# A change to a kernel

A Trainium2 kernel in raw Bass. Each change is traced through the code before it is run; then its result is given, and at the end why.

## The inputs

The reference program's inputs, by name, type and shape:

~~~text
x: float32 [8, 512, 256]
ctx_1024: float32 [8, 1024, 256]
g_xattn: float32 [1]
g_ffn: float32 [1]
L0_xattn_Wq: float32 [256, 512]
L0_xattn_Wk: float32 [256, 512]
L0_xattn_Wv: float32 [256, 512]
L0_xattn_Wo: float32 [512, 256]
L0_xattn_bo: float32 [256]
L0_ffn_router_weight: float32 [8, 256]
L0_ffn_ff_pre_act_weight: float32 [8, 1024, 256]
L0_ffn_gate_weight: float32 [8, 1024, 256]
L0_ffn_ff_post_act_weight: float32 [8, 256, 1024]
~~~

## The kernel

This version passes the check below. Parts that the changes do not touch are left out, as marked.

~~~python
from contextlib import ExitStack
import concourse.bass as bass
from concourse import mybir
from concourse.bass import ds
F32 = mybir.dt.float32
F32R = mybir.dt.float32r
BF16 = mybir.dt.bfloat16
I32 = mybir.dt.int32
U32 = mybir.dt.uint32
ALU = mybir.AluOpType
ACT = mybir.ActivationFunctionType
AX = mybir.AxisListType
P = 128
B, N, D = 8, 512, 256
# ... lines 15 to 17 left out
T = B * N
# ... lines 19 to 25 left out
E = 8
GROUPS = P // E
GT = T // GROUPS
FF = 1024
FC = FF // P
EPS = 1.1920929e-07
CAPACITY = (T * 2 * 5 + 4 * E - 1) // (4 * E)
WEIGHT_BITS = 30
CHUNK = 256
ST = CHUNK // P
WIDE = 384
WT = WIDE // P
LEAST_BLOCKS = 7
LEAST_CHUNKS = 4
EARLY = 3
LEAST_MORE = 2
MOST_CHUNKS = 2 * T // CHUNK + LEAST_CHUNKS * E
MOST_BLOCKS = ST * MOST_CHUNKS
PAD = LEAST_CHUNKS * CHUNK
PIECE = 512
PIECES = 3 * KC * FF // PIECE
PER_WEIGHT = PIECES // 3
BEHIND = 3
# ... lines 49 to 58 stand in the diff
    2: [("w", 1, 1)],
    3: [("k", 1, 1)],
    4: [("w", 1, 2), ("q", 1, 0)],
    6: [("w", 1, 3)],
    7: [("v", 1, 0)],
    8: [("v", 1, 1), ("k", 2, 0)],
    10: [("k", 2, 1)],
    12: [("h", 0, 0), ("v", 1, 2)],
    13: [("q", 2, 0)],
    14: [("v", 1, 3)],
    15: [("q", 3, 0)],
    16: [("h", 1, 0), ("w", 0, 0)],
    18: [("w", 0, 1)],
    19: [("l", 0, 0)],
    20: [("k", 3, 0), ("w", 0, 2)],
    21: [("k", 3, 1)],
    22: [("x", 0, 0), ("x", 1, 0)],
    23: [("v", 0, 0)],
    24: [("w", 0, 3), ("k", 0, 0)],
    27: [("q", 0, 0), ("r", 0, 0)],
    28: [("k", 0, 1), ("v", 0, 1)],
# ... lines 80 to 94 left out
LAST_JOBS = {u: [job for job in JOBS.get(u, []) if job not in LAST_STEPS_OF] +
# ... lines 96 to 101 left out
class Body:
    def __init__(self, b, prev, own, nxt, offset, before, table=JOBS):
        self.b, self.prev, self.own, self.nxt, self.before = b, prev, own, nxt, before
        self.offset = offset
        self.steps, place = [], offset
        for u in range(UNITS if own else END_STEPS if prev else len(START_JOBS)):
            mine = []
            if not own and not prev:
                self.steps.append([(START_JOBS[u], place)])
                place += 1
                continue
            if not prev:
                mine += FIRST_VALUES.get(u, [])
            if u % 4 in (1, 2) and (prev if u < 5 else own):
                mine.append(("o", ((u - 5) // 4 * 2 + u % 4 - 1) % (2 * H), 0))
            for job in table.get(u, []):
# ... lines 118 to 123 left out
                if wanted:
                    mine.append(job)
            self.steps.append([(job, place + i) for i, job in enumerate(mine)])
# ... lines 127 to 150 left out
MIDDLE.before = MIDDLE
# ... lines 152 to 159 left out
def build(nc, x, ctx_t, g_attn, g_ffn, wq, wk, wv, wo, bo, rw_t, w1_t, wg_t, w2_t, out):
    lists = nc.dram_tensor("lists", (E * ROWS, RW), F32, kind="Internal").ap()
    pads = nc.dram_tensor("pads", (N, RW), F32, kind="Internal").ap()
    weights_of = nc.dram_tensor("weights_of", (E * T + PAD, 1), F32, kind="Internal").ap()
    with ExitStack() as ctx:
        def sem(name):
            return ctx.enter_context(nc.semaphore(name))
        def tile(where, name, shape, dt=F32):
            return where.enter_context(nc.sbuf_tensor(name, shape, dt))
        ident = tile(ctx, "ident", [P, P])
        tanh_g = tile(ctx, "tanh_g", [P, 2])
        assigned = tile(ctx, "assigned", [P, E, T // P])
# ... lines 172 to 230 left out
        moe = ExitStack()
        def weight(name, dt=F32R):
            return tile(moe, name, [P, KC * FF], dt)
        w1_l0, wg_l0, w2_l0 = (weight(n) for n in ("w1_l0", "wg_l0", "w2_l0"))
        w1_h1, wg_h1 = (weight(n) for n in ("w1_h1", "wg_h1"))
        w1_raw, wg_raw = (weight(n, F32) for n in ("w1_raw", "wg_raw"))
        et_h = tile(moe, "et_h", [P, KC, WIDE], F32R)
        et_l = tile(moe, "et_l", [P, KC, WIDE], F32R)
        silu = tile(moe, "silu", [P, WIDE])
        tile(moe, "rest_of_q_l", [P, P])
        w2_raw = weight("w2_raw", F32)
        tile(moe, "kept_h_t", [P, KC, M // 2])
        e_rows = tile(moe, "e_rows", [P, WT, RW])
        early_weight = tile(moe, "early_weight", [P, EARLY, ST])
        early_token = tile(moe, "early_token", [P, EARLY, ST], U32)
        y_weight = tile(moe, "y_weight", [P, WT])
        next_token = tile(moe, "next_token", [P, WT])
        y_token = tile(moe, "y_token", [P, WT], U32)
        y_at = tile(moe, "y_at", [P, WT], U32)
        e_base = tile(moe, "e_base", [P, 1])
        threshold = tile(moe, "threshold", [P, 1], I32)
        candidate = tile(moe, "candidate", [P, 1], I32)
        raised = tile(moe, "raised", [P, 1], I32)
# ... lines 254 to 260 stand in the diff
        w1_h0, wg_h0, w2_h0 = (weight(n) for n in ("w1_h0", "wg_h0", "w2_h0"))
        w2_h1 = weight("w2_h1")
        w1_l1, wg_l1, w2_l1 = (weight(n) for n in ("w1_l1", "wg_l1", "w2_l1"))
        act_h = tile(moe, "act_h", [P, FC, WIDE], F32R)
        act_l = tile(moe, "act_l", [P, FC, WIDE], F32R)
        y = tile(moe, "y", [P, WT, D])
        y_early = tile(moe, "y_early", [P, EARLY, ST, D])
        zeros = tile(moe, "zeros", [P, 1, D])
        work = tile(moe, "work", [P, 5, GT])
        by_expert = tile(moe, "by_expert", [P, GT])
        act_f = tile(moe, "act_f", [P, 2, WIDE])
        w_raw = [w1_raw, wg_raw, w2_raw]
        w_h = [[w1_h0, wg_h0, w2_h0], [w1_h1, wg_h1, w2_h1]]
        w_l = [[w1_l0, wg_l0, w2_l0], [w1_l1, wg_l1, w2_l1]]
        moe.close()
        banks = ExitStack()
        scores = banks.enter_context(nc.psum_tensor("scores", [P, 2, M], F32))
        turned = banks.enter_context(nc.psum_tensor("turned", [P, KT, P], F32))
        ring = banks.enter_context(nc.psum_tensor("ring", [P, 2, 512], F32))
        banks.close()
        banks = ExitStack()
        ffn1 = banks.enter_context(nc.psum_tensor("ffn1", [P, 3, 512], F32))
# ... lines 283 to 327 left out
        search_seq = sem("search_seq")
# ... lines 329 to 337 left out
        fw_stored = sem("fw_stored")
        zeros_ready = sem("zeros_ready")
        lists_padded = sem("lists_padded")
        first_pads = sem("first_pads")
        w_loaded = [sem(f"w_loaded{i}") for i in range(3)]
        w_first_hi = sem("w_first_hi")
        w_hi = sem("w_hi")
        w_split = sem("w_split")
        rows_loaded = sem("rows_loaded")
        e_turned_done = sem("e_turned_done")
        et_hi = sem("et_hi")
        et_lo = sem("et_lo")
        et_more_hi = sem("et_more_hi")
        et_more_lo = sem("et_more_lo")
        ffn1_done = sem("ffn1_done")
        silu_done = sem("silu_done")
        act_done = sem("act_done")
        act_hi = sem("act_hi")
        act_lo = sem("act_lo")
        ffn2_done = sem("ffn2_done")
        y_done = [sem("y_done0"), sem("y_done1")]
# ... lines 359 to 364 stand in the diff
        token_copied = sem("token_copied")
        token_done = sem("token_done")
        base_done = sem("base_done")
        weight_here = sem("weight_here")
        added = sem("added")
        def alone(eng):
            eng.sem_inc(waited, 1)
        def wait_filled(eng, body, c):
            eng.wait_ge(filled, at(body.b, RING, c + 1))
        def wait_drained(eng, body, c):
            until(eng, drained[c % 2], at(body.b, RING // 2, c // 2 + 1))
        def wait_all_drained(eng, body, places):
            for bank in range(2):
                of_bank = [c for c in places if c % 2 == bank]
                if of_bank:
                    wait_drained(eng, body, max(of_bank))
        def first_raw(i):
            flat = x_sum[:, :, :].rearrange("p q d -> p (q d)")
            return ((wk, wk_h, wk_l, probs[:, 0, :]), (wq, wq_h, wq_l, probs[:, 1, :]),
                    (wv, wv_h, wv_l, flat))[i]
        def whole(t):
# ... lines 386 to 397 left out
        def closing(step, rows_of, up_part, down_part, early_end, search):
            def both(g, c):
# ... lines 400 to 411 left out
            for g in range(EARLY):
                for c in range(FC):
                    up_part(g, c)
                    down_part(g, c)
                    steps(*chain.get((g, c), ()))
# ... lines 417 to 422 left out
        def up_bank(c, i, blocks):
            if blocks == ST:
                return ffn1[:, c % 3, i * CHUNK:(i + 1) * CHUNK]
# ... lines 426 to 446 left out
        def _(sp):
# ... lines 448 to 538 left out
            def load_chunk(g):
# ... lines 540 to 542 left out
                load_rows(g * CHUNK, ST)
# ... lines 544 to 563 left out
            def expert(e):
                wides = sp.value_load(table[0:1, 4, ds(e, 1)], min_val=1, max_val=2)
                chunks = sp.value_load(table[0:1, 0, ds(e, 1)], min_val=1, max_val=T // CHUNK)
                before = sp.value_load(table[0:1, 1, ds(e, 1)], min_val=0, max_val=MOST_CHUNKS)
                with sp.Fori(0, wides) as j:
                    free = sp.snap(before + j + EARLY + 1)
                    row = sp.snap(e * ROWS + j * WIDE)
# ... lines 571 to 574 left out
                with sp.Fori(0, chunks) as j:
                    free = sp.snap(before + wides + j + EARLY + 1)
                    row = sp.snap(e * ROWS + wides * WIDE + j * CHUNK)
# ... lines 578 to 581 left out
            def rest_of_first():
                chunks = sp.value_load(table[0:1, 0, 0:1], min_val=LEAST_MORE,
                                       max_val=T // CHUNK)
                with sp.Fori(1, chunks) as j:
                    free = sp.snap(j + EARLY + 1)
                    row = sp.snap(j * CHUNK + EARLY * CHUNK)
# ... lines 588 to 598 left out
            total = sp.value_load(table[0:1, 3, 0:1], min_val=1, max_val=MOST_CHUNKS)
            free = sp.snap(total + EARLY + 1)
            blocks = sp.value_load(table[0:1, 3, 2:3], min_val=1, max_val=MOST_BLOCKS)
            all_added = sp.snap(blocks * 16 + 16 * ST)
# ... lines 603 to 611 left out
        def _(pool):
# ... lines 613 to 630 left out
            const(nc.gpsimd.iota(rows[:, :, D:D + 1], [[P, QT], [0, 1]], base=T + CHUNK,
# ... lines 632 to 654 left out
            def split_ctx(b, half):
# ... lines 656 to 658 left out
                nc.gpsimd.tensor_scalar(ctx_h[:, :, part], ctx_raw[:, :, :], 1.0, 1.0,
                                        ALU.mult, ALU.mult).then_inc(ctx_hi, 1)
# ... lines 661 to 668 left out
            def normalise(which, b, src, dst):
                pool.wait_ge(ln_ready[which], at(b, 1, 1))
                alone(pool)
                for q in range(QT):
                    nc.gpsimd.tensor_scalar(dst[:, q, 0:D], src[:, q, :],
                                            norm[:, which, 4, q:q + 1], norm[:, which, 5, q:q + 1],
                                            ALU.mult, ALU.add).then_inc(normed[which], 1)
# ... lines 676 to 694 left out
            def step(body, u):
                b = body.b
                if True:
                    if body is END and u == 0:
                        for n in (UNITS - 2, UNITS - 1):
# ... lines 700 to 702 left out
                            nc.gpsimd.tensor_scalar(probs[:, k, :], probs[:, k, :],
                                                    row_rec[:, k:k + 1], 1.0,
                                                    ALU.mult, ALU.mult).then_inc(scaled, 1)
                    elif u % 2 == 0 and (body.own if u > 0 else body.prev):
                        pool.wait_ge(rec_done, at(b, UNITS // 2, u // 2))
                        alone(pool)
                        for n in (u - 2, u - 1):
                            k = n % 4
                            nc.gpsimd.tensor_scalar(probs[:, k, :], probs[:, k, :],
                                                    row_rec[:, k:k + 1], 1.0,
                                                    ALU.mult, ALU.mult).then_inc(scaled, 1)
# ... lines 714 to 738 left out
                    if body.own and u == 14:
                        pool.wait_ge(sum_loaded, at(b, 16, 16))
                        pool.wait_ge(bias_done, 1)
                        nc.gpsimd.tensor_tensor(
                            x_sum[:, :, :], x_sum[:, :, :],
                            bias_o[:, :].unsqueeze(1).to_broadcast([P, QT, D]), ALU.add)\
# ... lines 745 to 763 left out
            for u in range(END_STEPS):
                step(END, u)
                if u == 9:
                    pool.wait_ge(zeros_ready, 1)
                    nc.gpsimd.dma_start(out[T:ROWS, :].rearrange("(q p) d -> p q d", p=P),
                                        zeros[:, :, :].to_broadcast([P, PAD // P, D]))\
                        .then_inc(added, 16)
                    nc.gpsimd.dma_start(weights_of[E * T:E * T + PAD, :]
# ... lines 772 to 780 left out
            nc.gpsimd.dma_start(weights_of[0:E * T, :].rearrange("(p k) o -> p (k o)", k=GT),
# ... lines 782 to 791 left out
            def scatter_add(n, blocks_before, blocks):
                pool.wait_ge(added, blocks_before * 16 + 16 * ST)
                for st in range(blocks):
# ... lines 795 to 797 left out
                    nc.gpsimd.indirect_dma_start(
                        out[:, :], bass.IndirectOffsetOnAxis(ap=y_token[:, st:st + 1], axis=0),
                        y[:, st, :], None, compute_op=ALU.add).then_inc(added, 16)
# ... lines 801 to 807 left out
            def add_early(g):
                pool.wait_ge(early_here, (g + 1) * ST * 16)
                for st in range(ST):
                    pool.wait_ge(y_done[st], g + 2)
                    nc.gpsimd.tensor_scalar(y_early[:, g, st, :], y_early[:, g, st, :],
                                            early_weight[:, g, st:st + 1], 1.0, ALU.mult, ALU.mult)\
                        .then_inc(early_scaled, 1)
                for st in range(ST):
                    pool.wait_ge(early_scaled, g * ST + st + 1)
                    nc.gpsimd.indirect_dma_start(
                        out[:, :], bass.IndirectOffsetOnAxis(ap=early_token[:, g, st:st + 1], axis=0),
                        y_early[:, g, st, :], None, compute_op=ALU.add).then_inc(early_added, 16)
            pool.wait_ge(table_done, 1)
            def first_expert():
                chunks = pool.value_load(table[0:1, 0, 0:1], min_val=LEAST_MORE,
                                         max_val=T // CHUNK)
                with pool.Fori(0, chunks) as j:
                    n = pool.snap(j + 0)
                    gather(n, ST)
                    scatter_add(n, pool.snap(j * ST), ST)
            def expert(e, early):
                wides = pool.value_load(table[0:1, 4, ds(e, 1)], min_val=1, max_val=2)
                chunks = pool.value_load(table[0:1, 0, ds(e, 1)], min_val=1, max_val=T // CHUNK)
                before = pool.value_load(table[0:1, 1, ds(e, 1)], min_val=0,
                                         max_val=MOST_CHUNKS)
                blocks = pool.value_load(table[0:1, 5, ds(e, 1)], min_val=0,
                                         max_val=MOST_BLOCKS)
# ... lines 835 to 841 left out
                with pool.Fori(0, wides) as j:
                    n = pool.snap(before + j)
                    gather(n, WT)
                    scatter_add(n, pool.snap(blocks + j * WT), WT)
                with pool.Fori(0, chunks) as j:
                    n = pool.snap(before + wides + j)
                    gather(n, ST)
                    scatter_add(n, pool.snap(blocks + wides * WT + j * ST), ST)
# ... lines 850 to 860 left out
        def _(pe):
# ... lines 862 to 993 left out
                    pe.wait_ge(small_loaded, 64)
                if body.own and u % 2 == 0:
                    make_scores(body, u)
                if body.prev if u < 2 else body.own:
                    turn(body, u - 2)
                for what, c in body.steps[u]:
                    run_job(body, u, what, c)
            pe.wait_ge(consts, CONSTS)
            for [(what, c)] in START.steps:
                run_job(START, NEXT_FROM, what, c)
            batches(pe, run)
            loops = []
            def search(slot):
                part = {1: 1, 5: 3, 6: 4, 9: 5}.get(slot)
                if part == 1:
                    pe.wait_ge(gate_seq, GATE_STEPS * B)
                    pe.wait_ge(rank_seq, RANK_STEPS * B)
                    for half in range(2):
                        last = nc.tensor.transpose(misc[:, half * P:(half + 1) * P],
                                                   assigned[:, :, half::2], ident[:, :])
                    last.then_inc(gathered, 1)
# ... lines 1015 to 1024 stand in the diff
                        nc.tensor.matmul(misc[:, 0:1], same_expert[:, :], counts[:, 0:1],
                                         start=True, stop=True).then_inc(summed, 1)
                if part == 4:
                    pe.wait_ge(masked, 1)
                    nc.tensor.matmul(misc[:, 0:1], same_expert[:, :], counts[:, 1:2],
                                     start=True, stop=True)
                    nc.tensor.matmul(misc[:, 1:2], before_it[:, :], counts[:, 2:3],
                                     start=True, stop=True).then_inc(ranked, 1)
                if part == 5:
                    pe.wait_ge(kept, 1)
                    nc.tensor.matmul(misc[:, GT:2 * GT], same_group[:, :], work[:, 3, :],
                                     start=True, stop=True).then_inc(wsum_done, 1)
            def turn_rows(loaded, blocks):
                pe.wait_ge(rows_loaded, loaded)
                for kc in range(KC):
                    for st in range(blocks):
                        last = nc.tensor.transpose(e_turned[:, kc, st * P:(st + 1) * P],
                                                   e_rows[:, st, kc * P:(kc + 1) * P], ident[:, :])
                last.then_inc(e_turned_done, 1)
            def up(g, c, parity):
                pe.wait_ge(act_done, g * FC + bank_free(c))
                for i in range(2):
                    for kc in range(KC):
                        cols = slice(kc * FF + c * P, kc * FF + (c + 1) * P)
                        last = passes(up_bank(c, i, ST),
                                      (w_h[parity][i][:, cols], w_l[parity][i][:, cols]),
                                      (et_h[:, kc, 0:CHUNK], et_l[:, kc, 0:CHUNK]),
# ... lines 1052 to 1121 left out
                if c == 0 and g > 0:
                    down(g - 1, FC - 1, 0)
                if c == FC - 2:
                    turn_rows(g * 16 + 32, ST)
            def early_down(g, c):
                if g == 0 and c >= BEHIND and (c - BEHIND) % 2 == 0:
                    pe.wait_ge(w_split, 2 * PER_WEIGHT + (c - BEHIND) // 2 + 1)
                if g == 0 and c == BEHIND:
                    wait_all_drained(pe, END, [END.where[("w", 1, j)] for j in (2, 3)])
                if c >= BEHIND:
                    down(g, c - BEHIND, 0)
            def early_end(g):
                if g == 0:
                    pe.wait_ge(w_split, PIECES)
                for c in range(FC - BEHIND, FC - 1):
                    down(g, c, 0)
            closing(step, rows_of, early, early_down, early_end, search)
            def first_expert():
                chunks = pe.value_load(table[0:1, 0, 0:1], min_val=LEAST_MORE, max_val=T // CHUNK)
                with pe.Fori(1, chunks) as j:
                    chunk(pe.snap(j + 0), 0, True)
# ... lines 1143 to 1149 stand in the diff
                    whole_chunk(pe.snap(before + j), parity, WT)
                with pe.Fori(0, chunks) as j:
                    whole_chunk(pe.snap(before + wides + j), parity, ST)
                return pe.snap(before + wides + chunks)
            chunk(0, 0, True)
            before = first_expert()
            for e in range(1, E):
                before = expert(e, e % 2, before)
        @block.scalar
        def _(act):
            act.sem_inc(y_done[0], 1)
            def hi(dst, src):
                return nc.scalar.activation(dst, src, ACT.Copy)
            def split_raw(i):
                _, dst, _, raw = first_raw(i)
                act.wait_ge(raw_loaded[i], 16)
                hi(whole(dst), raw).then_inc(raw_hi, 1)
            def split_first_ctx(half):
                act.wait_ge(first_ctx[half], 16)
                hi(ctx_h[:, :, half * (M // 2):(half + 1) * (M // 2)], first_ctx_raw(half))\
                    .then_inc(ctx_hi, 1)
# ... lines 1171 to 1210 left out
            def step(body, u):
                b = body.b
                if True:
# ... lines 1214 to 1231 left out
                    n = LAST_HIGHS.get(u) if body is LAST else END_HIGHS.get(u) if body is END else None
# ... lines 1233 to 1282 left out
            def chunk(n, follows, e=None, parity=None, pieces=()):
                g = n + EARLY
                for c in range(FC):
                    up_step(g, c, pieces[c] if c < len(pieces) else (), e, parity, ST, True)
                    if c == 0 and follows:
                        if e == 0:
                            finish_early(EARLY - 1)
                        else:
                            finish(n - 1, act.snap((n - 1) * ST), ST)
# ... lines 1292 to 1296 left out
            def up_step(g, c, pieces, e, parity, blocks, more):
                if True:
# ... lines 1299 to 1308 left out
                    if c == FC - 1 and more:
                        act.wait_ge(et_lo, g + 2)
                        hi(et_h[:, :, CHUNK:WIDE], e_turned[:, :, CHUNK:WIDE]).then_inc(et_more_hi, 1)
            def rows_of(g):
                act.wait_ge(e_turned_done, g + 2)
                hi(et_h[:, :, 0:CHUNK], e_turned[:, :, 0:CHUNK]).then_inc(et_hi, 1)
# ... lines 1315 to 1323 left out
            def first_expert():
                chunks = act.value_load(table[0:1, 0, 0:1], min_val=LEAST_MORE, max_val=T // CHUNK)
                with act.Fori(1, chunks) as j:
                    chunk(act.snap(j + 0), True)
                finish(act.snap(chunks - 1), act.snap((chunks - 1) * ST), ST)
            def expert(e, parity, pieces):
                wides = act.value_load(table[0:1, 4, ds(e, 1)], min_val=1, max_val=2)
                chunks = act.value_load(table[0:1, 0, ds(e, 1)], min_val=1, max_val=T // CHUNK)
                before = act.value_load(table[0:1, 1, ds(e, 1)], min_val=0, max_val=MOST_CHUNKS)
                blocks = act.value_load(table[0:1, 5, ds(e, 1)], min_val=0, max_val=MOST_BLOCKS)
                with act.Fori(0, wides) as j:
                    whole_chunk(act.snap(before + j), act.snap(blocks + j * WT), WT, e, parity, pieces)
# ... lines 1336 to 1338 left out
                with act.Fori(0, chunks) as j:
                    whole_chunk(act.snap(before + wides + j), act.snap(blocks + wides * WT + j * ST), ST,
# ... lines 1341 to 1345 left out
        def _(v):
# ... lines 1347 to 1357 left out
            def layer(which, b, src, part):
# ... lines 1359 to 1371 left out
                if part == 3:
                    after(3)
                    nc.vector.tensor_scalar(var, mean_var[:, which, :, 1], LN_EPS, None, ALU.add)\
                        .then_inc(var_done[which], 1)
                if part == 4:
                    v.wait_ge(pow_done[which], at(b, 1, 1))
                    nc.vector.scalar_tensor_tensor(w0, y0, -0.5, y0, ALU.mult, ALU.mult)\
                        .then_inc(ln_seq[which], 1)
                if part == 5:
                    after(4)
                    nc.vector.tensor_tensor(w1, w0, var, ALU.mult).then_inc(ln_seq[which], 1)
                if part == 6:
                    after(5)
                    nc.vector.scalar_tensor_tensor(scale, w1, 1.5, y0, ALU.add, ALU.mult)\
                        .then_inc(ln_seq[which], 1)
                if part == 7:
                    after(6)
                    nc.vector.scalar_tensor_tensor(shift, mean_var[:, which, :, 0], -1.0, scale,
                                                   ALU.mult, ALU.mult).then_inc(ln_ready[which], 1)
            def route(b, part):
# ... lines 1392 to 1403 left out
                if part == 2:
                    step(nc.vector.reduce_sum(gate1[:, 3, :], expd, AX.X))
                if part == 3:
                    step(nc.vector.reciprocal(gate1[:, 4, :], gate1[:, 3, :]))
                if part == 4:
                    step(nc.vector.tensor_tensor(prob, expd, wide(gate1[:, 4, :]), ALU.mult))
                k, of = (0, prob) if part < 10 else (1, others)
                if part in (5, 11):
                    step(nc.vector.reduce_max(gate1[:, k, :], of, AX.X))
                if part in (6, 12):
                    step(nc.vector.tensor_tensor(equal, of, wide(gate1[:, k, :]), ALU.is_equal))
                if part in (7, 13):
                    step(nc.vector.tensor_tensor(some, equal, ranks, ALU.mult))
                if part in (8, 14):
                    step(nc.vector.reduce_max(gate1[:, 5, :], some, AX.X))
# ... lines 1419 to 1421 left out
                if part == 10:
                    step(nc.vector.scalar_tensor_tensor(others, oh[:, 0, :, :], -2.0, prob,
                                                        ALU.mult, ALU.add))
                if part == 16:
                    nc.vector.tensor_tensor(chosen[:, :, :], oh[:, 0, :, :], oh[:, 1, :, :], ALU.add)\
                        .then_inc(chosen_done, 1)
                    step(nc.vector.scalar_tensor_tensor(mask, oh[:, 0, :, :], -1.0, oh[:, 1, :, :],
                                                        ALU.add, ALU.add))
                if part == 17:
                    step(nc.vector.tensor_tensor(gate1[:, 6, :], gate1[:, 0, :], gate1[:, 1, :],
                                                 ALU.add))
# ... lines 1433 to 1436 left out
                both, inverse = gate1[:, 0:2, :], twice(gate1[:, 3, :])
                first, rest, small = (quotient[:, k, :, :] for k in range(3))
                if part == 20:
                    step(nc.vector.tensor_tensor(first, both, inverse, ALU.mult))
                if part == 21:
                    step(nc.vector.tensor_tensor(rest, first, twice(gate1[:, 7, :]), ALU.mult))
                if part == 22:
                    step(nc.vector.tensor_tensor(small, both, rest, ALU.subtract))
                if part == 23:
                    step(nc.vector.tensor_tensor(rest, small, inverse, ALU.mult))
                if part == 24:
                    step(nc.vector.tensor_tensor(gate1[:, 4:6, :], first, rest, ALU.add))
                if part == 25:
                    step(nc.vector.tensor_tensor(
                        oh_x[:, :, :, :], oh[:, :, :, :],
                        gate1[:, 4:6, :].unsqueeze(3).to_broadcast([P, 2, QT, E]), ALU.mult))
                if part == 26:
                    step(nc.vector.tensor_tensor(some, mask, oh_x[:, 0, :, :], ALU.add))
                if part == 27:
                    step(nc.vector.tensor_tensor(
                        assigned[:, :, ds(b * QT, QT)].rearrange("p e q -> p q e"), some,
                        oh_x[:, 1, :, :], ALU.add))
            def place_rows(body, c):
# ... lines 1460 to 1466 left out
                nc.vector.tensor_tensor(gate[:, 7, :, :],
                                        bank[:, 0:QT * E].rearrange("p (q e) -> p q e", e=E),
                                        list_end[:, :].unsqueeze(1).to_broadcast([P, QT, E]),
                                        ALU.add).then_inc(rank_seq, 1)
                nc.vector.tensor_copy(rows[:, :, D], token[:, :]).then_inc(rank_seq, 1)
                after(2)
                nc.vector.tensor_tensor(list_end[:, :], list_end[:, :],
                                        bank[:, QT * E:(QT + 1) * E], ALU.add)\
                    .then_inc(drained[c % 2], 1)
                nc.vector.tensor_scalar(token[:, :], token[:, :], float(N), None, ALU.add)\
                    .then_inc(rank_seq, 1)
                nc.vector.tensor_tensor(oh_x[:, :, :, :], oh[:, :, :, :],
                                        gate[:, 7, :, :].unsqueeze(1).to_broadcast([P, 2, QT, E]),
                                        ALU.mult).then_inc(rank_seq, 1)
                after(4)
                nc.vector.reduce_sum(row_f[:, :, :], oh_x[:, :, :, :], AX.X).then_inc(rank_seq, 1)
                after(5)
                nc.vector.tensor_copy(list_row[:, :, :], row_f[:, :, :]).then_inc(list_row_done, 1)
            def drain(body, u, what, c):
# ... lines 1486 to 1492 left out
                if kind == "l":
                    logits = bank[:, 0:QT * E].rearrange("p (q e) -> p q e", e=E)
                    wait_filled(v, body, c)
                    nc.vector.reduce_max(gate1[:, 2, :], logits, AX.X).then_inc(gate_seq, 1)
# ... lines 1497 to 1501 left out
                if kind == "w":
# ... lines 1503 to 1509 left out
                    nc.vector.scalar_tensor_tensor(part, bank[:, 0:D], tanh_g[:, 0:1], part,
                                                   ALU.mult, ALU.add).then_inc(drained[c % 2], 1)
# ... lines 1512 to 1514 left out
                if kind == "q":
                    last = nc.vector.scalar_tensor_tensor(
                        q_l[:, i % 2, :], bank, SCALE, q_h[:, i % 2, :].bitcast(F32),
                        ALU.mult, ALU.subtract)
# ... lines 1519 to 1532 left out
            def highest(b, n):
                k = n % 4
                v.wait_ge(scores_done, at(b, UNITS, n + 1))
                nc.vector.tensor_reduce(
                    neg_max[:, k:k + 1], scores[:, n % 2, :].rearrange("p (a c) -> p a c", a=2),
                    AX.XY, ALU.max, negate=True).then_inc(neg_done, 1)
# ... lines 1539 to 1547 left out
            def between(body, u, gap):
                b = body.b
                if body.prev:
                    n = {(6, 4): 0, (7, 4): 1, (8, 0): 2, (8, 3): 3, (9, 4): 4, (10, 0): 5, (10, 2): 6, (10, 4): 7}.get((u, gap))
# ... lines 1552 to 1555 left out
                    if body is END and u == 11 and gap == 0:
                        v.wait_ge(ln_ready[1], at(b - 1, 1, 1))
                        for q in range(QT):
                            nc.vector.tensor_scalar(rows[:, q, 0:D], x_sum[:, q, :],
                                                    norm[:, 1, 4, q:q + 1], norm[:, 1, 5, q:q + 1],
                                                    ALU.mult, ALU.add).then_inc(normed[1], 1)
# ... lines 1562 to 1566 left out
                if body.nxt:
                    n = {(12, 4): 0, (13, 0): 1, (13, 4): 2, (14, 0): 3, (15, 0): 4, (15, 4): 5,
                         (16, 0): 6, (16, 4): 7}.get((u, gap))
# ... lines 1570 to 1576 left out
            def step(body, u):
                b = body.b
                if True:
                    if body is LAST and u == 28:
                        wait_drained(v, body, body.where[("r", 0, 0)])
                        nc.vector.tensor_scalar(list_end[:, 0:1], list_end[:, 0:1],
                                                float(EARLY * CHUNK), None, ALU.max)\
                            .then_inc(gap_done, 1)
                    if body is FIRST and u == 7:
                        v.wait_ge(tanh_done, 1)
                        nc.vector.tensor_scalar(bias_o[:, :], bias_o[:, :], tanh_g[:, 0:1], None,
                                                ALU.mult).then_inc(bias_done, 1)
# ... lines 1589 to 1639 left out
            def start():
# ... lines 1641 to 1646 left out
                    .then_inc(ctx_split, 1)
                for part in range(4, 8):
                    layer(0, 0, x_in, part)
                v.wait_ge(ln_ready[0], 1)
                for q in range(QT):
                    nc.vector.tensor_scalar(x_in[:, q, :], x_in[:, q, :], norm[:, 0, 4, q:q + 1],
                                            norm[:, 0, 5, q:q + 1], ALU.mult, ALU.add)\
                        .then_inc(normed[0], 1)
                split_first(0)
                split_first(1)
                drain(START, NEXT_FROM, *x0)
                drain(START, NEXT_FROM, *x1)
                drain(START, NEXT_FROM, *k0)
                split_first(2)
                drain(START, NEXT_FROM, *q0)
                drain(START, NEXT_FROM, *k1)
            v.wait_ge(consts, CONSTS)
            start()
            batches(v, run)
            def own(ins):
                ins.then_inc(search_seq, 1)
# ... lines 1668 to 1674 stand in the diff
                    own(nc.vector.tensor_tensor(table_f[:, 0, :], list_end[:, :], expert_row[:, :],
                                                ALU.subtract))
                    v.wait_ge(search_seq, 1)
                    own(nc.vector.tensor_scalar(table[:, 1, :], table_f[:, 0, :], float(P - 1), None, ALU.add))
                    own(nc.vector.reduce_max(table_f[:, 2, 0:1], table_f[:, 0, :], AX.X))
                    v.wait_ge(search_seq, 3)
                    own(nc.vector.tensor_scalar(table[:, 3, :], table[:, 1, :], P.bit_length() - 1, None,
                                                ALU.arith_shift_right))
                    own(nc.vector.tensor_scalar(table_f[:, 2, 1:2], table_f[:, 2, 0:1], float(CAPACITY),
                                                float(WEIGHT_BITS - 1), ALU.is_gt, ALU.mult))
                    v.wait_ge(search_seq, 5)
                    own(nc.vector.tensor_scalar(table[:, 2, :], table[:, 3, :], float(LEAST_BLOCKS), None,
                                                ALU.max))
                    v.wait_ge(search_seq, 6)
                    own(nc.vector.tensor_scalar(table[:, 5, :], table[:, 2, :], 1, None,
                                                ALU.arith_shift_right))
                    own(nc.vector.tensor_copy(table_f[:, 3, :], table[:, 2, :]))
                    v.wait_ge(search_seq, 8)
                    own(nc.vector.tensor_copy(table_f[:, 5, :], table[:, 5, :]))
                    v.wait_ge(search_seq, 9)
                    own(nc.vector.scalar_tensor_tensor(table_f[:, 4, :], table_f[:, 5, :], 2.0,
                                                       table_f[:, 3, :], ALU.mult, ALU.subtract))
                    own(nc.vector.tensor_tensor(table_f[:, 6, 0:1], table_f[:, 3, 0:1], table_f[:, 5, 0:1],
                                                ALU.subtract))
                    v.wait_ge(search_seq, 11)
                    own(nc.vector.tensor_scalar(table_f[:, 4, :], table_f[:, 4, :], 2.0, None, ALU.add))
                    own(nc.vector.tensor_scalar(table_f[:, 6, 0:1], table_f[:, 6, 0:1],
                                                float(EARLY + LEAST_MORE), float(EARLY),
                                                ALU.max, ALU.subtract))
                if part == 7:
                    v.wait_ge(search_seq, 13)
                    own(nc.vector.scalar_tensor_tensor(table_f[:, 0, :], table_f[:, 4, :], float(-WT),
                                                       table_f[:, 3, :], ALU.mult, ALU.add))
                    v.wait_ge(search_seq, 14)
                    own(nc.vector.tensor_scalar(table_f[:, 0, :], table_f[:, 0, :], 0.5, None, ALU.mult))
                    own(nc.vector.memset(table_f[:, 4, 0:1], 0.0))
                    v.wait_ge(search_seq, 16)
                    own(nc.vector.tensor_copy(table_f[:, 0, 0:1], table_f[:, 6, 0:1]))
                    own(nc.vector.tensor_scalar(table_f[:, 3, 0:1], table_f[:, 6, 0:1], float(ST), None,
                                                ALU.mult))
                    v.wait_ge(search_seq, 18)
                    own(nc.vector.tensor_tensor(table_f[:, 5, :], table_f[:, 4, :], table_f[:, 0, :], ALU.add))
                    own(nc.vector.tensor_copy(table[:, 0, :], table_f[:, 0, :]))
                    own(nc.vector.tensor_copy(table[:, 4, :], table_f[:, 4, :]))
                    v.wait_ge(search_seq, 21)
                    own(nc.vector.tensor_tensor_scan(table_f[:, 1, :], table_f[:, 5, :], table_f[:, 5, :], 0.0,
# ... lines 1721 to 1727 stand in the diff
                    nc.vector.tensor_copy(table[:, 3, 2:3], table_f[:, 6, E - 1:E])
                    nc.vector.tensor_copy(table[:, 3, 0:1], table_f[:, 1, E - 1:E]).then_inc(table_done, 1)
                if part == 1:
                    own(nc.vector.memset(threshold[:, :], 0))
                    own(nc.vector.memset(bit_f[:, :], float(1 << (WEIGHT_BITS - 1))))
                    v.wait_ge(search_seq, TABLED + 2)
                    own(nc.vector.tensor_copy(bit[:, :], bit_f[:, :]))
                    v.wait_ge(gathered, 1)
                    own(nc.vector.tensor_copy(by_expert[:, :], misc[:, 0:GT]))
                if part == 2:
                    v.wait_ge(search_seq, TABLED + 4)
                    v.wait_ge(table_done, 1)
                    turns = v.value_load(table[0:1, 3, 1:2], min_val=1, max_val=WEIGHT_BITS)
                    with v.Fori(0, turns) as i:
                        def after(n):
                            v.wait_ge(search_bits, i * 5 + n)
                        def step(ins):
                            ins.then_inc(search_bits, 1)
                        v.wait_ge(search_seq, TABLED + 4)
                        step(nc.vector.tensor_tensor(candidate[:, :], threshold[:, :], bit[:, :],
                                                     ALU.bitwise_or))
                        after(1)
                        nc.vector.tensor_scalar(work[:, 0, :], by_expert[:, :], candidate[:, :].bitcast(F32),
                                                0.0, ALU.is_ge, ALU.add, accum_out=counts[:, 0:1])\
                            .then_inc(counted, 1)
                        v.wait_ge(summed, i + 1)
                        step(nc.vector.tensor_scalar(raised[:, :], misc[:, 0:1], float(CAPACITY),
                                                     bit_f[:, 0:1], ALU.is_ge, ALU.mult))
# ... lines 1756 to 1759 left out
                        step(nc.vector.tensor_scalar(bit_f[:, :], bit_f[:, :], 0.5, None, ALU.mult))
                        after(5)
                if part == 3:
                    nc.vector.tensor_scalar(above, by_expert[:, :], lowest, 0.0, ALU.is_gt, ALU.add,
                                            accum_out=counts[:, 1:2])
                    nc.vector.tensor_scalar(equal, by_expert[:, :], lowest, 0.0, ALU.is_equal, ALU.add,
                                            accum_out=counts[:, 2:3]).then_inc(masked, 1)
                    v.wait_ge(masked, 1)
                    own(nc.vector.tensor_tensor_scan(rank, equal, equal, 0.0, ALU.add, ALU.bypass))
                if part == 4:
                    v.wait_ge(ranked, 1)
                    own(nc.vector.tensor_copy(counts[:, 3:4], misc[:, 0:1]))
                    v.wait_ge(search_seq, TABLED + 6)
                    own(nc.vector.tensor_tensor(counts[:, 0:1], misc[:, 1:2], counts[:, 3:4], ALU.add))
                    v.wait_ge(search_seq, TABLED + 7)
                    own(nc.vector.tensor_scalar(room, rank, counts[:, 0:1], float(CAPACITY),
                                                ALU.add, ALU.is_le))
                    v.wait_ge(search_seq, TABLED + 8)
                    own(nc.vector.tensor_tensor(rank, equal, room, ALU.mult))
                    v.wait_ge(search_seq, TABLED + 9)
                    own(nc.vector.tensor_tensor(room, rank, above, ALU.add))
                    v.wait_ge(search_seq, TABLED + 10)
                    nc.vector.tensor_tensor(keep, by_expert[:, :], room, ALU.mult).then_inc(kept, 1)
                if part == 6:
                    v.wait_ge(wsum_done, 1)
                    own(nc.vector.tensor_scalar(rank, misc[:, GT:2 * GT], EPS, None, ALU.max))
                    v.wait_ge(search_seq, TABLED + 11)
                    own(nc.vector.reciprocal(room, rank))
                    v.wait_ge(search_seq, TABLED + 12)
                    v.wait_ge(kept, 1)
                    nc.vector.scalar_tensor_tensor(by_expert[:, :], keep, tanh_g[:, 1:2], room,
                                                   ALU.mult, ALU.mult).then_inc(fw_done, 1)
            def finish(n, blocks_before, blocks):
# ... lines 1793 to 1795 left out
                nc.vector.tensor_scalar(y[:, 1, :], ffn2[:, 1, 0:D], y_weight[:, 1:2], None,
                                        ALU.mult).then_inc(y_done[1], 1)
# ... lines 1798 to 1803 left out
            def low_rows(n):
                v.wait_ge(et_hi, n)
                lo(et_l[:, :, 0:CHUNK], e_turned[:, :, 0:CHUNK], et_h[:, :, 0:CHUNK]).then_inc(et_lo, 1)
# ... lines 1807 to 1813 left out
            def place_rows_of(n, blocks_before, blocks):
# ... lines 1815 to 1818 left out
                nc.vector.tensor_scalar(y_at[:, 0:blocks], next_token[:, 0:blocks], e_base[:, 0:1], None,
                                        ALU.add).then_inc(token_done, 1)
            def chunk(n, follows, e=None, parity=None, pieces=()):
                g = n + EARLY
                for c in range(FC):
                    up_step(g, c, pieces[c - 1] if 0 < c <= len(pieces) else (), e, parity, ST, n)
                    if c == 0 and follows:
                        if e == 0:
                            finish_early(EARLY - 1)
                        else:
                            finish(n - 1, v.snap((n - 1) * ST), ST)
# ... lines 1830 to 1844 left out
            def up_step(g, c, pieces, e, parity, blocks, n):
                cols = slice(0, blocks * P)
                v.wait_ge(silu_done, g * FC + c + 1)
                nc.vector.tensor_tensor(act_f[:, c % 2, cols], up_bank(c, 0, blocks), silu[:, cols],
                                        ALU.mult).then_inc(act_done, 1)
# ... lines 1850 to 1852 left out
                    low_piece(e, parity, p)
                v.wait_ge(act_hi, g * FC + c + 1)
                lo(act_l[:, c, cols], act_f[:, c % 2, cols], act_h[:, c, cols]).then_inc(act_lo, 1)
                if c == FC - 1 and n is not None:
                    v.wait_ge(et_more_hi, n + 1)
                    lo(et_l[:, :, CHUNK:WIDE], e_turned[:, :, CHUNK:WIDE], et_h[:, :, CHUNK:WIDE])\
                        .then_inc(et_more_lo, 1)
            def rows_of(g):
                see_tokens(g * 16 + 16, ST)
                low_rows(g + 1)
            def early(g, c):
                up_step(g, c, (), 0, 0, ST, None)
                if c == 0 and g > 0:
                    finish_early(g - 1)
                if c == 4:
                    v.wait_ge(token_seen, g + 2)
                    nc.vector.tensor_copy(early_token[:, g, :], next_token[:, 0:ST])\
                        .then_inc(early_copied, 1)
                if c == 6:
                    v.wait_ge(early_copied, g + 1)
                    see_tokens(g * 16 + 32, ST)
# ... lines 1874 to 1879 stand in the diff
            v.wait_ge(table_done, 1)
            def next_base():
                nc.vector.tensor_scalar(e_base[:, :], e_base[:, :], float(T), None, ALU.add)\
                    .then_inc(base_done, 1)
            def first_expert():
                chunks = v.value_load(table[0:1, 0, 0:1], min_val=LEAST_MORE, max_val=T // CHUNK)
                with v.Fori(1, chunks) as j:
                    chunk(v.snap(j + 0), True)
                finish(v.snap(chunks - 1), v.snap((chunks - 1) * ST), ST)
                next_base()
            def expert(e, parity, pieces):
                wides = v.value_load(table[0:1, 4, ds(e, 1)], min_val=1, max_val=2)
                chunks = v.value_load(table[0:1, 0, ds(e, 1)], min_val=1, max_val=T // CHUNK)
                before = v.value_load(table[0:1, 1, ds(e, 1)], min_val=0, max_val=MOST_CHUNKS)
                blocks = v.value_load(table[0:1, 5, ds(e, 1)], min_val=0, max_val=MOST_BLOCKS)
                v.wait_ge(base_done, e + 1)
                with v.Fori(0, wides) as j:
                    whole_chunk(v.snap(before + j), v.snap(blocks + j * WT), WT, e, parity, pieces)
                with v.Fori(0, chunks) as j:
                    whole_chunk(v.snap(before + wides + j), v.snap(blocks + wides * WT + j * ST), ST,
                                e, parity, ())
# ... lines 1901 to 1904 left out
def kernel(x, ctx_1024, g_xattn, g_ffn, L0_xattn_Wq, L0_xattn_Wk, L0_xattn_Wv, L0_xattn_Wo,
# ... lines 1906 to 1914 left out
    arrays = {
        "x": flat(x, T),
# ... lines 1917 to 1931 left out
    return result.results[0]["out"][:T].reshape(B, N, D)
~~~

## The check

Each version is built for the chip and then run in the instruction-level simulator with its race detector on. The run must end, and the outputs must be finite and agree with the reference within bounds. A version can fail by a data race, a semaphore race, a deadlock, NaN or inf, wrong values, a read of memory that it has not written, or a refusal by the build. The simulator fills memory that was never written with NaN and refuses most reads of bytes that still belong to an earlier tile.

## Change 1, to the kernel above

~~~diff
--- before.py
+++ after.py
@@ -49,10 +49,12 @@
 ROWS = T + PAD
 ONCE = [[[p] for p in range(h * PIECES // 2, (h + 1) * PIECES // 2)] for h in range(2)]
 TWICE = [[2 * n, 2 * n + 1] for n in range(PIECES // 2)]
-FILL_A = 32
+FILL_A = 16
 WIDE_PIECES = [[0, 1], [2, 3], [4, 5], [6, 7], [8, 9], [10], [11]]
 LAG = 4
-TABLED = 23
+TABLED = 27
+FIELD = 6
+PER_WORD = 4
 RW = D + 4
 JOBS = {
     0: [("w", 1, 0), ("k", 1, 0)],
@@ -254,7 +256,7 @@
         bit = tile(moe, "bit", [P, 1], I32)
         bit_f = tile(moe, "bit_f", [P, 1])
         counts = tile(moe, "counts", [P, 4])
-        table_f = tile(moe, "table_f", [P, 7, E])
+        table_f = tile(moe, "table_f", [P, 9, E])
         table = tile(moe, "table", [P, 6, E], I32)
         tile(moe, "rest_of_x_in", [P, FILL_A])
         tile(moe, "kept_sum_and_rows", [P, QT * D + QT * RW + D + KC * E])
@@ -359,6 +361,7 @@
         gap_done = sem("gap_done")
         early_copied = sem("early_copied")
         early_here = sem("early_here")
+        powers = sem("powers")
         early_scaled = sem("early_scaled")
         early_added = sem("early_added")
         token_seen = sem("token_seen")
@@ -1015,10 +1018,9 @@
                     pe.wait_ge(more_done, E + 1)
                 if part == 3:
                     pe.wait_ge(table_done, 1)
-                    for e in range(1, E):
-                        loops.append((pe.value_load(table[0:1, 4, e:e + 1], min_val=1, max_val=2),
-                                      pe.value_load(table[0:1, 0, e:e + 1], min_val=1,
-                                                    max_val=T // CHUNK)))
+                    for k in range(2):
+                        loops.append(pe.value_load(table[0:1, 3, 3 + k:4 + k], min_val=1,
+                                                   max_val=(1 << FIELD * PER_WORD) - 1))
                     turns = pe.value_load(table[0:1, 3, 1:2], min_val=1, max_val=WEIGHT_BITS)
                     with pe.Fori(0, turns) as i:
                         pe.wait_ge(counted, i + 1)
@@ -1143,7 +1145,9 @@
                 down(pe.snap(chunks + EARLY - 1), FC - 1, 0)
                 return chunks
             def expert(e, parity, before):
-                wides, chunks = loops[e - 1]
+                both = loops[(e - 1) // PER_WORD] >> FIELD * ((e - 1) % PER_WORD)
+                wides = pe.snap(both % 4)
+                chunks = pe.snap((both >> 2) % (1 << FIELD - 2))
                 if e == 1:
                     pe.wait_ge(w_split, 2 * PIECES)
                 with pe.Fori(0, wides) as j:
@@ -1668,7 +1672,7 @@
             above, equal, rank, keep, room = (work[:, k, :] for k in range(5))
             lowest = threshold[:, :].bitcast(F32)
             def search(slot):
-                part = {0: 0, 1: 7, 2: 1, 3: 2, 4: 3, 6: 4, 9: 6}.get(slot)
+                part = {0: 0, 1: 7, 2: 1, 3: 2, 4: 3, 8: 4, 9: 6}.get(slot)
                 if part == 0:
                     v.wait_ge(drained[END.where[("r", 0, 0)] % 2],
                               at(B, RING // 2, END.where[("r", 0, 0)] // 2 + 1))
@@ -1721,7 +1725,16 @@
                                                      ALU.add, ALU.bypass))
                     own(nc.vector.tensor_tensor_scan(table_f[:, 6, :], table_f[:, 3, :], table_f[:, 3, :], 0.0,
                                                      ALU.add, ALU.bypass))
+                    own(nc.vector.scalar_tensor_tensor(table_f[:, 7, :], table_f[:, 0, :], 4.0,
+                                                       table_f[:, 4, :], ALU.mult, ALU.add))
+                    v.wait_ge(search_seq, 24)
+                    v.wait_ge(powers, PER_WORD)
+                    own(nc.vector.tensor_tensor(table_f[:, 7, :], table_f[:, 7, :], table_f[:, 8, :], ALU.mult))
+                    v.wait_ge(search_seq, 25)
+                    own(nc.vector.reduce_sum(table_f[:, 2, 2:3], table_f[:, 7, 1:1 + PER_WORD], AX.X))
+                    own(nc.vector.reduce_sum(table_f[:, 2, 3:4], table_f[:, 7, 1 + PER_WORD:E], AX.X))
                     v.wait_ge(search_seq, TABLED)
+                    nc.vector.tensor_copy(table[:, 3, 3:5], table_f[:, 2, 2:4])
                     nc.vector.tensor_scalar(table[:, 3, 1:2], table_f[:, 2, 1:2], 1.0, None, ALU.add)
                     nc.vector.tensor_tensor(table[:, 1, :], table_f[:, 1, :], table_f[:, 5, :], ALU.subtract)
                     nc.vector.tensor_tensor(table[:, 5, :], table_f[:, 6, :], table_f[:, 3, :], ALU.subtract)
@@ -1874,6 +1887,8 @@
             def nothing(*_):
                 pass
             nc.vector.memset(e_base[:, :], 0.0).then_inc(base_done, 1)
+            for k in range(PER_WORD):
+                nc.vector.memset(table_f[:, 8, 1 + k:E:PER_WORD], float(1 << FIELD * k)).then_inc(powers, 1)
             closing(step, rows_of, early, nothing, nothing, search)
             v.wait_ge(base_done, 1)
             chunk(0, True, 0, 0, TWICE)
~~~

### Trace

1. Hunks in order.
   - Constants: `FILL_A` 32 to 16, `TABLED` 23 to 27, new `FIELD = 6` and `PER_WORD = 4`.
   - `table_f` grows from `[P, 7, E]` to `[P, 9, E]`. `table` follows it and moves; `rest_of_x_in` shrinks.
   - A new semaphore `powers`.
   - PE part 3: fourteen value loads become two, from `table[0:1, 3, 3]` and `table[0:1, 3, 4]`.
   - PE `expert`: unpacks `wides` and `chunks` by shift and remainder.
   - Vector `search`: part 4 moves from slot 6 to slot 8.
   - Vector part 7: four new `own` instructions on rows 0, 4, 7, 8 and 2 of `table_f`, plus one copy to `table[:, 3, 3:5]`.
   - Before `closing`: four memsets into row 8 of `table_f`, each incrementing `powers`.

2. Space. Per partition, `table_f` was 7*8*4 = 224 bytes and becomes 288, a growth of 64. `rest_of_x_in` goes from 128 to 64 bytes, a loss of 64. All four sizes are multiples of 32, so rounding to 32 bytes would not disturb the sum. Tiles from `kept_sum_and_rows` on keep their addresses. No space fault.

3. Count of `search_seq`. Part 0 has thirteen `own` calls: row 0 (1), table 1 (2), max (3), table 3 (4), excess bits (5), table 2 (6), table 5 (7), rows 3 and 5 (8, 9), row 4 and row 6 (10, 11), row 4 and row 6 again (12, 13). Part 7 follows: 14, 15, memset 16, copy 17, row 3 18, row 5 19, two copies 20 and 21, scans 22 and 23. The new instructions make 24 (pack), 25 (product), 26 and 27 (sums). `TABLED = 27` agrees, and so do `wait_ge(search_seq, 24)` and `25`. The pack reads rows 0 and 4, finished by the wait at 21. Later waits are relative to `TABLED`: part 1 makes +1 to +4, part 3's scan +5, part 4 begins with +6. These close.

4. Does the integer packing lose bits? Row 7 receives `4*chunks + wides`. For e >= 1, row 4 is `2*floor(blocks/2) - blocks + 2`, which is 1 or 2. The largest list is T = 4096 rows, 32 blocks: wides 2, chunks (32 - 6)/2 = 13, field 54, below 64. The least is 7 blocks: wides 1, chunks 2, field 9. Four fields take 24 bits and the word stays below 2^24, so the fp32 sums are exact. The load bound is (1 << 24) - 1. This closes.

5. Do the columns line up? The first sum covers columns 1 to 4, the second columns 5 to 7. The powers memsets use `1 + k:E:PER_WORD`: k = 0 gives columns 1 and 5 the value 1; k = 1 gives 2 and 6 the value 64; k = 2 gives 3 and 7 the value 4096; k = 3 gives column 4 only, the value 2^18. On the PE, e = 1 takes word 0 shift 0, e = 4 word 0 shift 18, e = 5 word 1 shift 0, e = 7 word 1 shift 12. `both % 4` gives wides; `(both >> 2) % 16` gives chunks. The fields match. Whether the builder accepts `>>` and `%` on a loaded value is not shown.

6. Who writes each element of row 8 before it is read? The list in step 5 names columns 1, 2, 3, 4, 5, 6, 7. Column 0 is absent. The reader is
   `own(nc.vector.tensor_tensor(table_f[:, 7, :], table_f[:, 7, :], table_f[:, 8, :], ALU.mult))`,
   which covers all eight columns of row 8, column 0 included. Could another line write column 0? The printed writers of `table_f` touch rows 0 to 6 in parts 0 and 7, row 7 by the new pack and the product, and row 8 only by the memsets. The row exists only since this change, and the diff adds no other writer.

7. What do the bytes of `table_f[:, 8, 0]` hold? The filler name `rest_of_x_in` and the order of tiles show these small tiles lying over `x_in`. With each tile rounded to 32 bytes, as the sum suggests, `e_rows` to `rest_of_x_in` fill 1024 floats, the size of `x_in`. The bytes thus last belonged to `x_in`, and under the name `table_f` nothing has written them. The check refuses most reads of bytes that still belong to an earlier tile; had they never been written they would be NaN. Does the result matter? The product's column 0 is excluded by `table_f[:, 7, 1:1 + PER_WORD]` and `1 + PER_WORD:E`, so no output depends on it. The read itself still happens, once, on every schedule.

8. Row 7 and row 2 under the same question. Row 7 is written whole by the pack before the product, with the wait at 24 between. In row 2, columns 2 and 3 are written by the two sums and read by the copy after `wait_ge(search_seq, TABLED)`. Both close.

9. Publication to the PE. `nc.vector.tensor_copy(table[:, 3, 3:5], table_f[:, 2, 2:4])` comes before the copy carrying `.then_inc(table_done, 1)` on the same queue; the Trainium skill gives VectorE as strict FIFO. The old values of `table[:, 3, 3:5]` were read by the instruction counted at 6, waited long before. The PE loads follow `pe.wait_ge(table_done, 1)`. The two loaded registers stay live until the experts, fewer than the previous fourteen.

10. `powers`. Four memsets precede `closing` on the vector queue, each adding 1, and the only wait is `v.wait_ge(powers, PER_WORD)`. It is met exactly and cannot deadlock. The memsets' bytes over `x_in` lie beside those of `e_base`, memset at the same place; the last printed use of `x_in` by the "x" jobs prepares the last batch. The complete ordering of those readers is in lines left out.

11. The move of part 4 to slot 8. PE part 4 at slot 6 waits `masked`, incremented by vector part 3 at slot 4, and raises `ranked`. Vector part 4 at slot 8 waits `ranked` and raises `kept`. PE part 5 at slot 9 waits `kept`, writes `misc[:, GT:2 * GT]` and raises `wsum_done`, which vector part 6 at slot 9 awaits. The printed search writes nothing over `misc[:, 0:2]` between slots 6 and 8. No cycle appears among these waits, and the numbering of `search_seq` is unchanged, as parts 3 and 4 keep their order.

12. Weighing. Packing, counts, space and the moved slot hold on the printed lines. One fault is certain on every schedule: the product in part 7 reads `table_f[:, 8, 0]`, which no memset with `1 + k` reaches and which still holds data of the earlier tile. Its value is discarded, so wrong outputs are not the expected form; refusal of the read is. The remaining doubt is whether the simulator applies that refusal to this overlay. Forecast: an unwritten or stale read.

Verdict before the run: it reads memory that it has not written, or goes out of bounds (chance of passing: 17 in 100).

### Result

The version read memory that it had not written, or went out of bounds.

~~~text
RuntimeError: Attempt to read data for sbuf tensor table_f (id: 91) accessed memory that's potentially conflicting with
  - x_in (line 170, 
~~~

## Trying a fix

Steps 6 and 7 found it: the refused read of `table_f` (id 91) is the product's `table_f[:, 8, :]`, whose unwritten column 0 still belongs to `x_in`. The message is cut after "line 170". Narrowing the product to columns 1 to 7 suffices; no sum uses column 0.

~~~diff
--- before.py
+++ after.py
@@ -1730,5 +1730,6 @@
                     v.wait_ge(search_seq, 24)
                     v.wait_ge(powers, PER_WORD)
-                    own(nc.vector.tensor_tensor(table_f[:, 7, :], table_f[:, 7, :], table_f[:, 8, :], ALU.mult))
+                    own(nc.vector.tensor_tensor(table_f[:, 7, 1:E], table_f[:, 7, 1:E], table_f[:, 8, 1:E],
+                                                ALU.mult))
                     v.wait_ge(search_seq, 25)
                     own(nc.vector.reduce_sum(table_f[:, 2, 2:3], table_f[:, 7, 1:1 + PER_WORD], AX.X))
~~~

The four memsets write exactly columns 1 to 7 of row 8, and the product now reads only those. The sums read the same columns of row 7. The instruction count stays at 27 and no tile changes size, so waits and addresses stand. What remains is a fault the stopped run may have hidden: the unpacked loop bounds on the tensor engine, or part 4 at slot 8. Neither shows an error on printed lines. Chance of passing: 86 in 100.

The patched version passed the check.

The run confirms that the narrowed product no longer draws the refusal, and that nothing behind it failed in this check; the patched version was not run on a chip. The patch cures the fault: the read of column 0 is gone. It gives up no overlap and no part of the change. The unpacked loop bounds and part 4 at slot 8 passed only together with the rest, so neither was tested alone.

## Why change 1 failed

The deciding rule is the check's own: most reads of bytes that still belong to an earlier tile are refused, this product's among them, even where the value read is discarded. Before the change `table_f` had no row 8, so neither the strided memsets nor this product existed.

On a chip (not run) the code points to no harm. The product is elementwise, and both sums start at column 1 or later, so column 0 of row 7 reaches no printed reader.

The trace in hindsight. The trace's forecast was right, and steps 6 and 7 decided it. The 4096-byte sum, the `search_seq` counts to 27, the fields 9 and 54 and the column list recount correctly. But step 4 bounds the field by the longest and shortest lists, which do not give its extremes: 31 blocks give wides 1 and chunks 14, field 57, and 8 blocks give wides 2 and chunks 1, field 6. Both still fit in six bits, so its conclusion stands.

Step 10 is false in "lie beside those of `e_base`": with the same rounding, six tiles of 32 bytes, 192 bytes in all, stand between `e_base` and `table_f`. Its "last printed use of `x_in` by the "x" jobs" does not hold either: the printed code uses `x_in` only in `start()`, for the first batch.

Step 10 left the order of the memsets after the readers of `x_in` to lines left out, and step 5 left open whether `>>` and `%` build. The patched version keeps both, as well as the slot move and the `FILL_A` trim, so this check accepts them together.

To carry over. When a tile is laid over an earlier buffer, list the elements written before each read of it and compare them with the full slice of that read, even where the extra element's result is discarded.
